# A change to a kernel

A Trainium2 kernel in raw Bass for eight cores. Each change is traced through the code before it is run; then its result is given, and at the end why.

## The inputs

The reference program's inputs, by name, type and shape, before any split over the cores:

~~~text
x: float32 [8, 64, 512]
ctx_1024: float32 [8, 1024, 256]
L0_xattn_Wq: float32 [512, 2048]
L0_xattn_Wk: float32 [256, 2048]
L0_xattn_Wv: float32 [256, 2048]
L0_xattn_Wo: float32 [2048, 512]
L0_xattn_gq: float32 [128]
L0_xattn_gk: float32 [128]
L0_attn_W_in: float32 [512, 512]
L0_attn_W_gate: float32 [2048, 512]
L0_attn_b_gate: float32 [2048]
L0_attn_rms_w: float32 [128]
L0_attn_W_out: float32 [512, 512]
L0_ffn_attn_norm_w: float32 [512]
L0_ffn_q_w: float32 [2048, 512]
L0_ffn_k_w: float32 [512, 512]
L0_ffn_v_w: float32 [512, 512]
L0_ffn_o_w: float32 [512, 2048]
L0_ffn_q_norm_w: float32 [128]
L0_ffn_k_norm_w: float32 [128]
L0_ffn_ffn_norm_w: float32 [512]
L0_ffn_gate_w: float32 [8, 512]
L0_ffn_wg: float32 [8, 352, 512]
L0_ffn_wu: float32 [8, 352, 512]
L0_ffn_wd: float32 [8, 512, 352]
L1_xattn_Wq: float32 [512, 512]
L1_xattn_bq: float32 [512]
L1_xattn_Wk: float32 [256, 512]
L1_xattn_bk: float32 [512]
L1_xattn_Wv: float32 [256, 512]
L1_xattn_bv: float32 [512]
L1_xattn_Wkv_dca: float32 [256, 1024]
L1_xattn_bkv_dca: float32 [1024]
L1_xattn_qn_w: float32 [32]
L1_xattn_qn_b: float32 [32]
L1_xattn_kn_w: float32 [32]
L1_xattn_kn_b: float32 [32]
L1_xattn_kn_dca_w: float32 [32]
L1_xattn_kn_dca_b: float32 [32]
L1_xattn_Wo: float32 [512, 512]
L1_xattn_bo: float32 [512]
L1_attn_wq: float32 [512, 512]
L1_attn_bq: float32 [512]
L1_attn_wk: float32 [512, 512]
L1_attn_bk: float32 [512]
L1_attn_wv: float32 [512, 512]
L1_attn_bv: float32 [512]
L1_attn_wo: float32 [512, 512]
L1_attn_bo: float32 [512]
L1_ffn_ln_w: float32 [512]
L1_ffn_ln_b: float32 [512]
L1_ffn_W1: float32 [2048, 512]
L1_ffn_b1: float32 [2048]
L1_ffn_W2: float32 [512, 2048]
L1_ffn_b2: float32 [512]
~~~

## The kernel

This version passes the check below. Parts that the changes do not touch are left out, as marked.

~~~python
from contextlib import ExitStack
import concourse.bass as bass
import numpy as np
from concourse import mybir
F32 = mybir.dt.float32
F32R = mybir.dt.float32r
BF16 = mybir.dt.bfloat16
I32 = mybir.dt.int32
ALU = mybir.AluOpType
ACT = mybir.ActivationFunctionType
AX = mybir.AxisListType
CORES = 8
P = 128
T, D = 64, 512
FC = D // P
KEYS, C = 1024, 256
KT, CC = KEYS // P, C // P
H = 16
PAIRS = H // 2
HD0, HD1 = 128, 32
N0, N1 = H * HD0, H * HD1
NG = N0 // 512
RING = 4
QUARTERS = 4
HG = 512 // HD0
DCA = 16
G = 4
NH = 4
E, I = 8, 352
IH = I // 2
IC, IR = 4, I // 4
SLOTS, EARLY = 5, 3
DH = D // 2
LOWEST = -3.0e38
THIRD_ORDER = 3.0 / 8.0
MXB = 32
ROUNDER = 1.5 * 2.0 ** 23
PARTS, PART = 8, 4 * D
PART_SLOTS = 3
HF = 4 * D // 2
EARLY_VALUES = 2
HC = H // 4
(B_ATT0, B_CELL, B_CAUSAL, B_EXPERTS, B_ATT1, B_LINEAR, B_MX) = range(7)
class Steps:
    def __init__(self, sem):
        self.sem, self.n = sem, 0
    def link(self, eng, ins):
        self.n += 1
        ins.then_inc(self.sem, 1)
        eng.wait_ge(self.sem, self.n)
class Kit:
    def __init__(self, nc, dram):
        self.nc, self.dram = nc, dram
        self.buf, self.loaded = {}, {}
        self.sems, self.used, self.spent = [], set(), []
        self.dve = Steps(nc.alloc_semaphore("dve_step"))
    def sem(self, name):
        self.sems.append(self.nc.alloc_semaphore(name))
        return self.sems[-1]
    def close(self):
        self.spent = self.sems + [self.loaded.pop(name) for name in sorted(self.used)]
        self.sems, self.used = [], set()
    def clear_spent(self):
        self.nc.clear_and_free_semaphores(self.spent)
        self.spent = []
    def ps(self, name, shape, ctx, dt=F32):
        return ctx.enter_context(self.nc.psum_tensor("ps_" + name, shape, dt))
    def load(self, sp, name, src=None, dst=None, as_name=None):
        key = as_name or name
        self.loaded[key] = self.nc.alloc_semaphore("loaded_" + key)
        sp.dma_start(self.buf[name][:] if dst is None else dst,
                     self.dram[name] if src is None else src).then_inc(self.loaded[key], 16)
    def arrived(self, eng, *names):
        for name in names:
            self.used.add(name)
            eng.wait_ge(self.loaded[name], 16)
def place(k, ctx, buffers):
    nc = k.nc
    base, top = -(-nc.sbuf_base // 64) * 64, nc.sbuf_top
    ctx.enter_context(nc.sbuf_tensor("sb_all", [P, (top - base) // 4 - 16], F32))
    size_of = {F32: 4, F32R: 4, BF16: 2}
    sizes = {b[0]: -(-int(np.prod(b[1][1:])) * size_of[b[2]] // 64) * 64 for b in buffers}
    def addresses(order):
        placed, at_of = [], {}
        for name, _, _, first, last in sorted(buffers, key=order):
            at = base
            for low, high in sorted((low, high) for low, high, f, l in placed if f <= last and first <= l):
                if at + sizes[name] <= low:
                    break
                at = max(at, high)
            placed.append((at, at + sizes[name], first, last))
            at_of[name] = at
        return max(high for _, high, _, _ in placed), at_of
# ... lines 94 to 237 left out
def shared_rooms(k):
# ... lines 239 to 267 left out
    b["l0a_w_in"], b["l0a_w_out"] = [b["l0x_fold_room"][:, i * 2048:(i + 1) * 2048].rearrange("p (f n) -> p f n", f=FC) for i in range(2)]
def wait(eng, sem, value):
    if value > 0:
        eng.wait_ge(sem, value)
def rsqrt(k, dve, y, v, t):
    nv, link = k.nc.vector, k.dve.link
    column = len(v.shape) == 2 and v.shape[1] == 1
    def weigh():
        if column:
            link(dve, nv.tensor_scalar(t, y, v, y, ALU.mult, ALU.mult))
        else:
            link(dve, nv.tensor_tensor(t, y, y, ALU.mult))
            link(dve, nv.tensor_tensor(t, t, v, ALU.mult))
# ... lines 281 to 289 left out
    nv, link = k.nc.vector, k.dve.link
# ... lines 291 to 304 left out
    nv, link = k.nc.vector, k.dve.link
    small = k.buf["ln_small"]
    parts, stats, v, t, inverse, both = small[:, 0:6], small[:, 6:8], small[:, 8:9], small[:, 9:10], small[:, 10:11], small[:, 11:12]
# ... lines 308 to 317 left out
def products(pe, out, pairs):
    for n, (lhsT, rhs) in enumerate(pairs):
        last = pe.matmul(out, lhsT, rhs, start=(n == 0), stop=(n == len(pairs) - 1))
    return last
def split_pairs(a, b):
    return [(a[0], b[0]), (a[0], b[1]), (a[1], b[0])]
def keep_warm(k, pe, bank, n):
    ident = k.buf["ident"][:]
    for _ in range(n):
        pe.matmul(bank[:, 0:2 * P], ident, ident.unsqueeze(1).to_broadcast([P, 2, P]), start=True, stop=True)
def tokens_to_features(k, pe, out, xn):
    for f in range(FC):
        last = pe.transpose(out[:, f * T:(f + 1) * T], xn[:, f * P:(f + 1) * P], k.buf["ident"][0:T, 0:T])
    return last
def packed(pe, out, x, weight, n, first, width):
    for c in range(n):
        for half in range(2):
            part = weight[c] if isinstance(weight, list) else weight[:, c]
            last = pe.matmul(out[half * T:(half + 1) * T, :], x[:, c, :], part[:, first[half]:first[half] + width],
                             start=(c == 0), stop=(c == n - 1))
    return last
def output_rows(pe, bank, x, weight, n):
    return packed(pe, bank[:, 0:DH], x, weight, n, (0, DH), DH)
def add_rows(nv, x, bank):
    for half in range(2):
        last = nv.tensor_tensor(x[:, half * DH:(half + 1) * DH], x[:, half * DH:(half + 1) * DH], bank[half * T:(half + 1) * T, 0:DH], ALU.add)
    return last
def turn(k, pe, out, rows, n):
    for i in range(n):
        last = pe.transpose(out[:, i * P:(i + 1) * P], rows[:, i * P:(i + 1) * P], k.buf["ident"][:])
    return last
def halves_first(t):
    return t.rearrange("p (a j) t -> p j a t", a=2)
def flat(bank):
    return bank[:, 0:FC * T].rearrange("p (f n) -> p f n", f=FC)
def attend0_block(k):
    nc, b = k.nc, k.buf
    with ExitStack() as ctx:
# ... lines 356 to 360 left out
        S = lambda what: k.sem("att0_" + what)
# ... lines 362 to 367 left out
        scores_done, scaled, maxed, top_turned, top_ready, top_read, spread = (
            S("scores_done"), S("scaled"), S("maxed"), S("top_turned"), S("top_ready"), S("top_read"), S("spread"))
# ... lines 370 to 372 left out
        z, zmax, top, rk = b["att0_z"], b["att0_zmax"], b["att0_top"], b["rk0"]
# ... lines 374 to 377 left out
        def keys_of(part, c, t):
            return part[:, t // 2, c, (t % 2) * P:(t % 2 + 1) * P]
        def slot(half, t):
            return ps[:, 4 + t % 4, :] if half == 0 else ps[:, t % 2, :]
        with nc.Block() as block:
            @block.sync
            def _(sp):
                def load_ctx(q):
                    k.load(sp, "ctxT", k.dram["ctxT_parts"][q], b["ctxT"][:, q], f"ctxT_quarter{q}")
                def load_weights(g):
                    k.load(sp, "l0x_wk", k.dram["l0x_wk"][g], b["l0x_wk"][:, g], f"l0x_wk{g}")
                def load(*names):
                    for name in names:
                        k.load(sp, name, dst=b[name])
# ... lines 392 to 413 left out
            def _(pool):
# ... lines 415 to 424 left out
                for half in range(2):
                    for t in range(1, KT):
                        pool.wait_ge(exp_done, half * KT + t + 1)
                        wait(pool, added, half * (KT - 1) + t - 1)
                        before = z[:, half, 0, :] if t == 1 else zmax[:, half, :]
                        ng.tensor_tensor(zmax[:, half, :], before, z[:, half, t, :], ALU.add).then_inc(added, 1)
            @block.tensor
            def _(pe):
                def key_norms(n):
                    g, t = divmod(n, KT)
                    if t == 0:
                        pe.wait_ge(weights_split, g + 1)
                    if g == 0 and t % 2 == 0:
                        pe.wait_ge(ctx_split, t // 2 + 1)
                    wait(pe, squared, n - RING + 1)
                    pairs = []
                    for c in range(CC):
                        pairs += split_pairs([keys_of(x, c, t) for x in (th, tl)], [x[:, g % 2, c, :] for x in (wh, wl)])
                    products(pe, ps[:, n % RING, :], pairs).then_inc(keys_done, 1)
                def scores(half, t):
                    if half == 0:
                        wait(pe, scaled, t - 3)
                    else:
                        wait(pe, scaled, KT + t - 1 if t > 1 else 0)
                    pairs = []
                    for c in range(CC):
                        pairs += split_pairs([keys_of(x, c, t) for x in (th, tl)], [x[:, half, c, :] for x in (b["rows0_hi"], b["rows0_lo"])])
                    products(pe, slot(half, t), pairs).then_inc(scores_done, 1)
                def turn_max(half):
                    pe.wait_ge(maxed, (half + 1) * (KT - 1))
                    wait(pe, top_read, half)
                    turn(k, pe, ps_top, zmax[:, half, :], 4).then_inc(top_turned, 1)
                def spread_max(half):
                    pe.wait_ge(top_ready, half + 1)
                    for i in range(4):
                        last = pe.matmul(ps_max[half][:, i * P:(i + 1) * P], top[:, half, i:i + 1].to_broadcast([P, P]), b["ident"][:], start=True, stop=True)
                    last.then_inc(spread, 1)
                def weigh(half, t):
                    pe.wait_ge(exp_done, half * KT + t + 1)
                    for c in range(CC):
                        last = pe.matmul(out_banks[half][:, c, :], b["ctxK"][:, t, c * P:(c + 1) * P], z[:, half, t, :], start=(t == 0), stop=(t == KT - 1))
                    if t == KT - 1:
                        last.then_inc(means_done, 1)
                def add_up(half):
                    pe.wait_ge(added, (half + 1) * (KT - 1))
                    wait(pe, sums_read, half)
                    for i in range(4):
                        last = pe.matmul(ps_sum[:, 4 * half + i:4 * half + i + 1], zmax[:, half, i * P:(i + 1) * P], b["ones"][:], start=True, stop=True)
                    last.then_inc(sums_done, 1)
                for n in range(units):
# ... lines 475 to 489 left out
                    if n == 20:
                        k.arrived(pe, "l0x_wkT")
                        for half in range(2):
                            pe.wait_ge(qT_ready, 2 if half else 1)
                            for c in range(CC):
                                for i in range(8):
# ... lines 496 to 522 left out
            def _(act):
                activation = nc.scalar.activation
                def high_ctx(q):
                    k.arrived(act, f"ctxT_quarter{q}")
                    activation(th[:, q], b["ctxT"][:, q], ACT.Identity).then_inc(ctx_high, 1)
                def high_w(g):
                    k.arrived(act, f"l0x_wk{g}")
                    wait(act, keys_done, KT * (g - 1))
                    activation(wh[:, g % 2], b["l0x_wk"][:, g], ACT.Identity).then_inc(weights_high, 1)
                high_ctx(0)
# ... lines 533 to 536 left out
                for n in range(units):
                    act.wait_ge(keys_done, n + 1)
                    wait(act, summed, n - RING + 1)
                    activation(b["kn_squares"][:, n % RING, :], ps[:, n % RING, :], ACT.Square).then_inc(squared, 1)
                    if n in (KT, 2 * KT):
# ... lines 542 to 558 left out
                def exponentials(half, t):
                    act.wait_ge(lowered, half * KT + t + 1)
                    activation(z[:, half, t, :], z[:, half, t, :], ACT.Exp).then_inc(exp_done, 1)
# ... lines 562 to 571 left out
            def _(dve):
                nv, link = nc.vector, k.dve.link
                def low_ctx(q):
                    dve.wait_ge(ctx_high, q + 1)
                    nv.tensor_tensor(tl[:, q], b["ctxT"][:, q], th[:, q].bitcast(F32), ALU.subtract).then_inc(ctx_split, 1)
                def add_squares(n):
                    g, t = divmod(n, KT)
                    dve.wait_ge(squared, n + 1)
                    nv.tensor_reduce(b["kn_ss"][:, t, HG * g:HG * (g + 1)],
                                     b["kn_squares"][:, n % RING, :].rearrange("p (h d) -> p h d", d=HD0), AX.X, ALU.add).then_inc(summed, 1)
                def key_roots(g):
                    dve.wait_ge(summed, KT * (g + 1))
                    v, y, tmp = [x[:, :, HG * g:HG * (g + 1)] for x in (b["kn_ss"], rk, b["kn_root"])]
                    link(dve, nv.tensor_scalar(v, v, 1.0 / HD0, 1e-5, ALU.mult, ALU.add))
                    rsqrt(k, dve, y, v, tmp)
                def scale_scores(half, t):
                    dve.wait_ge(scores_done, half * KT + t + 1)
                    nv.tensor_tensor(in_heads(z[:, half, t, :]), in_heads(slot(half, t)),
                                     rk[:, t, 8 * half:8 * half + 8].unsqueeze(2).to_broadcast([P, 8, T]), ALU.mult).then_inc(scaled, 1)
                    if t:
                        dve.wait_ge(scaled, half * KT + t + 1)
                        wait(dve, maxed, half * (KT - 1) + t - 1)
                        before = z[:, half, 0, :] if t == 1 else zmax[:, half, :]
                        nv.tensor_tensor(zmax[:, half, :], before, z[:, half, t, :], ALU.max).then_inc(maxed, 1)
                def read_top(half):
                    dve.wait_ge(top_turned, half + 1)
                    nv.tensor_reduce(top[:, half, :], ps_top.rearrange("p (i n) -> p i n", i=4), AX.X, ALU.max).then_inc(top_ready, 1)
                    dve.wait_ge(top_ready, half + 1)
                    dve.sem_inc(top_read, 1)
                def lower(half, t):
                    if t == 0:
                        dve.wait_ge(spread, half + 1)
                    nv.tensor_tensor(z[:, half, t, :], z[:, half, t, :], ps_max[half], ALU.subtract).then_inc(lowered, 1)
                def shares(half):
                    dve.wait_ge(sums_done, half + 1)
                    link(dve, nv.reciprocal(share[:, 4 * half:4 * half + 4], ps_sum[:, 4 * half:4 * half + 4]))
                    dve.sem_inc(sums_read, 1)
# ... lines 609 to 656 left out
def cell_block(k):
    nc, b = k.nc, k.buf
    with ExitStack() as ctx:
# ... lines 660 to 665 left out
        S = lambda what: k.sem("cell_" + what)
# ... lines 667 to 676 left out
            def _(sp):
                for name in ("l1x_wk", "l1x_bk", "l0f_aux", "l0f_gate_w"):
                    k.load(sp, name)
                for i in range(2):
                    k.load(sp, "l0f_wqk", k.dram["l0f_wqk"][:, 2 * i:2 * i + 2, :],
                           b[f"wqk_room{i}"][:].rearrange("p (f n) -> p f n", f=2), f"l0f_wqk{i}")
                k.load(sp, "l0f_wv", dst=b["l0f_wv"])
                for name in ("l1x_ctx_dca", "l1x_wdk", "l1x_bk_dca", "l1x_norm_vecs"):
                    k.load(sp, name)
                sp.wait_ge(out_done, 1)
                k.load(sp, "l0f_wo", dst=b["l0f_wo"])
                load_expert(k, sp, 0)
            @block.gpsimd
            def _(pool):
                k.clear_spent()
# ... lines 692 to 811 left out
def load_expert(k, sp, e):
    slot = e % SLOTS
    k.load(sp, "l0f_up", k.dram["l0f_up"][e], k.buf[f"l0f_up{slot}"][:], f"up{e}")
    k.load(sp, "l0f_down", k.dram["l0f_down"][e], k.buf[f"l0f_down{slot}"][:], f"down{e}")
def load_part(k, sp, i):
    k.load(sp, "l1f_part", k.dram["l1f_w"][i], k.buf[f"l1f_part{i % PART_SLOTS}"][:], f"part{i}")
def exponents(k, dve, i):
    nv, link = k.nc.vector, k.dve.link
    top, inverse = [k.buf[f"l1f_{what}{i % 2}"] for what in ("part_top", "part_inverse")]
    raw = k.buf[f"l1f_part{i % PART_SLOTS}"]
    k.arrived(dve, f"part{i}")
    link(dve, nv.tensor_reduce(top[:], in_blocks(raw[:]), AX.X, ALU.max, apply_absolute_value=True))
    link(dve, nv.tensor_scalar(top[:], top[:], 2.0 ** -120, None, ALU.max))
    link(dve, nv.tensor_scalar(top[:].bitcast(I32), top[:].bitcast(I32), 0x7F800000, None, ALU.bitwise_and))
    return nv.tensor_scalar(inverse[:].bitcast(I32), top[:].bitcast(I32), -1.0, float(260 << 23), ALU.mult, ALU.add)
def block_scale(k, i, out):
    return k.nc.vector.tensor_scalar(out, k.buf[f"l1f_part_top{i % 2}"][:], -2.0 ** -6, None, ALU.mult)
class PartSteps:
    def __init__(self, k):
        self.rounders_ready, self.exps_ready, self.scaled, self.shifted, self.rounded = (
            k.sem("part_" + what) for what in ("rounders_ready", "exps_ready", "scaled", "shifted", "rounded"))
def part_of(k, i):
    return k.buf[f"l1f_part{i % PART_SLOTS}"][:]
def scale_part(k, pool, steps, i):
    pool.wait_ge(steps.exps_ready, i + 1)
    inverse = k.buf[f"l1f_part_inverse{i % 2}"][:].unsqueeze(2).to_broadcast([P, PART // MXB, MXB])
    k.nc.gpsimd.tensor_tensor(in_blocks(part_of(k, i)), in_blocks(part_of(k, i)), inverse, ALU.mult).then_inc(steps.scaled, 1)
def round_part(k, act, steps, i):
    raw, rounders = part_of(k, i), k.buf["l1f_rounders"]
    act.wait_ge(steps.rounders_ready, 2)
    act.wait_ge(steps.scaled, i + 1)
    k.nc.scalar.activation(raw, raw, ACT.Identity, bias=rounders[:, 0:1]).then_inc(steps.shifted, 1)
    act.wait_ge(steps.shifted, i + 1)
    k.nc.scalar.activation(raw, raw, ACT.Relu, bias=rounders[:, 1:2], scale=-1.0).then_inc(steps.rounded, 1)
def causal_block(k, steps):
    nc, b = k.nc, k.buf
    A = H + G
    R = A // 2
    with ExitStack() as ctx:
# ... lines 851 to 854 left out
        S = lambda what: k.sem("l0f_" + what)
# ... lines 856 to 878 left out
        with nc.Block() as block:
            @block.sync
            def _(sp):
                for e in range(1, EARLY):
                    load_expert(k, sp, e)
                for i in range(2):
                    load_part(k, sp, i)
                sp.wait_ge(qk_done, 3)
                for e in range(EARLY, SLOTS):
                    load_expert(k, sp, e)
                sp.wait_ge(v_done, 1)
                load_part(k, sp, 2)
            @block.gpsimd
            def _(pool):
                ng = nc.gpsimd
                swap, mask, before = b["l0f_swap"], b["l0f_mask"], b["l0f_before"]
                k.clear_spent()
                ng.memset(apart[:], 0.0).then_inc(apart_zeroed, 1)
                ng.memset(swap[:], 0.0).then_inc(zeroed, 1)
                ng.memset(mask[:], 0.0).then_inc(zeroed, 1)
                ng.memset(before[:], 1.0).then_inc(zeroed, 1)
                pool.wait_ge(zeroed, 3)
                for n, base in enumerate((64, -64)):
# ... lines 902 to 904 left out
                for n, half in enumerate((mask[0:T, :], mask[T:, :])):
                    ng.affine_select(out=half, in_=half, compare_op=ALU.is_ge, fill=LOWEST, base=0,
                                     pattern=[[-1, T]], channel_multiplier=1).then_inc(const_ready, 1)
                    pool.wait_ge(const_ready, n + 3)
                ng.affine_select(out=before[:], in_=before[:], compare_op=ALU.is_ge, fill=0.0, base=-1,
                                 pattern=[[1, E], [-1, E]], channel_multiplier=0).then_inc(const_ready, 1)
                for n, (first, last) in enumerate(parts):
# ... lines 912 to 1060 left out
def quantise(k, dve, x, out, y, small):
    nv, link = k.nc.vector, k.dve.link
    p, n = x.shape[0], x.shape[1]
    top, inverse = small[0:p, 0, 0:n], small[0:p, 1, 0:n]
    over = lambda v: v.unsqueeze(2).to_broadcast([p, n, MXB])
    link(dve, nv.tensor_reduce(top, x, AX.X, ALU.max, apply_absolute_value=True))
    link(dve, nv.tensor_scalar(top, top, 2.0 ** -120, None, ALU.max))
    link(dve, nv.tensor_scalar(top.bitcast(I32), top.bitcast(I32), 0x7F800000, None, ALU.bitwise_and))
    link(dve, nv.tensor_scalar(inverse.bitcast(I32), top.bitcast(I32), -1.0, float(260 << 23), ALU.mult, ALU.add))
# ... lines 1070 to 1073 left out
def in_blocks(v):
    return v.rearrange("p (n m) -> p n m", m=MXB)
def experts_block(k, steps):
    nc, b = k.nc, k.buf
    with ExitStack() as ctx:
# ... lines 1079 to 1084 left out
        S = lambda what: k.sem("moe_" + what)
# ... lines 1086 to 1100 left out
        with nc.Block() as block:
            @block.sync
            def _(sp):
                def part(i):
                    wait(sp, part_done, i - PART_SLOTS + 1)
                    load_part(k, sp, i)
                k.load(sp, "ctxT1", k.dram["ctxT"])
# ... lines 1108 to 1119 left out
            def _(pool):
                k.clear_spent()
                for i in range(2, PARTS):
                    scale_part(k, pool, steps, i)
                pool.wait_ge(rk_ready, 1)
                for t in range(0, KT // 2, 2):
                    normalise_keys(k, t).then_inc(keys_normed, 1)
            @block.tensor
            def _(pe):
                def up(e):
                    k.arrived(pe, f"up{e}")
                    wait(pe, inner_ready, e - 1)
                    packed(pe, ps_u[:, e % 2, 0:I], b["l0f_h2T"], up_cols(e), FC, (0, I), I).then_inc(up_done, 1)
                def turn_inner(e):
                    pe.wait_ge(inner_ready, e + 1)
                    wait(pe, innerT_ready, e)
                    for j in range(2):
                        last = pe.transpose(ps_i[0:IR, e % 2, j * P:(j + 1) * P], inner[:, e % 2, j * IR:(j + 1) * IR], b["ident"][:])
                    last.then_inc(inner_turned, 1)
                def down(e):
                    k.arrived(pe, f"down{e}")
                    pe.wait_ge(innerT_ready, e + 1)
                    for c in range(IC):
                        for half in range(2):
                            last = pe.matmul(ps_d[half * T:(half + 1) * T, 0:DH], innerT[:, e % 2, c % 2, (c // 2) * T:(c // 2 + 1) * T],
                                             down_rows(e)[:, c, half * DH:(half + 1) * DH], start=(e == 0 and c == 0), stop=(e == E - 1 and c == IC - 1))
                    last.then_inc(down_done, 1)
                def turn_part(i):
                    pe.wait_ge(part_done, i + 1)
                    wait(pe, stored, i)
                    for r in range(4):
                        for c in range(4):
                            dst = ps_w[:, c, r, :] if i < 4 else ps_w[:, r, c, :]
                            last = pe.transpose(dst, quant[i % 2][:, (4 * r + c) * P:(4 * r + c + 1) * P], ident16[:])
                    last.then_inc(turned, 1)
                def keys(t):
                    if t == 0:
                        k.arrived(pe, "ctxT1")
                        pe.wait_ge(route_shifted, 1)
                    wait(pe, keys_stored, t)
                    products(pe, ps_l[:], [(b["ctxT1"][:, c, t * P:(t + 1) * P], b["l1x_wk"][:, c, :]) for c in range(CC)]).then_inc(keys_done, 1)
                k.arrived(pe, "l0f_gate_w")
# ... lines 1162 to 1179 left out
            def _(act):
                activation = nc.scalar.activation
                def store_part(i):
                    act.wait_ge(turned, i + 1)
                    if i < 4:
                        dst, src = w1T[:, :, i * D:(i + 1) * D], ps_w[:].rearrange("p c r n -> p c (r n)")
                    else:
                        dst, src = w2T[:, :, (i - 4) * P:(i - 3) * P], ps_w[:].rearrange("p r c n -> p (r c) n")
                    activation(dst, src, ACT.Identity).then_inc(stored, 1)
                activation(ident16[:], b["ident"][:], ACT.Identity).then_inc(ident_copied, 1)
                def square_keys(t):
                    act.wait_ge(keys_stored, t + 1)
                    wait(act, keys_summed, t)
                    activation(b["l1x_squares"][:], b["l1x_keys"][:, t, :], ACT.Square).then_inc(keys_squared, 1)
                def up_tanh(e):
                    act.wait_ge(up_done, e + 1)
                    wait(act, inner_turned, e - 1)
                    activation(inner[:, e % 2], ps_u[:, e % 2, 0:IH], ACT.Tanh, scale=0.5).then_inc(tanh_done, 1)
                act.wait_ge(route_shifted, 1)
                activation(b["l0f_route"][:, 0], b["l0f_route"][:, 0], ACT.Exp).then_inc(route_exp, 1)
                up_tanh(0)
                for e in range(E):
                    if e + 1 < E:
                        up_tanh(e + 1)
                    act.wait_ge(inner_turned, e + 1)
                    wait(act, down_done, e - 1)
                    activation(innerT[:, e % 2], ps_i[0:IR, e % 2, 0:2 * P].rearrange("p (j n) -> p j n", j=2), ACT.Identity).then_inc(innerT_ready, 1)
                    if e:
# ... lines 1208 to 1219 left out
            def _(dve):
                nv, link = nc.vector, k.dve.link
                def finish(i):
                    dve.wait_ge(steps.rounded, i + 1)
                    wait(dve, scale_ready, i - 1)
                    wait(dve, turned, i - 1)
                    nv.scalar_tensor_tensor(in_blocks(quant[i % 2][:]), in_blocks(part_of(k, i)), -127.0, over(scales[i % 2]), ALU.add, ALU.mult).then_inc(part_done, 1)
                for i in range(2):
# ... lines 1228 to 1251 left out
                def store_keys(t):
                    dve.wait_ge(keys_done, t + 1)
                    nv.tensor_tensor(b["l1x_keys"][:, t, :], ps_l[:], b["l1x_bk"][:], ALU.add).then_inc(keys_stored, 1)
                def sum_keys(t):
                    dve.wait_ge(keys_squared, t + 1)
                    sum_squares(k, t).then_inc(keys_summed, 1)
# ... lines 1258 to 1282 left out
def value_rows(k, pe, out, t):
    return products(pe, out, [(k.buf["ctxT1"][:, c, t * P:(t + 1) * P], k.buf["l1x_wv"][:, c, :]) for c in range(CC)])
def sum_squares(k, t):
    return k.nc.vector.tensor_reduce(k.buf["l1x_ss"][:, t, :], k.buf["l1x_squares"][:].rearrange("p (h d) -> p h d", d=HD1), AX.X, ALU.add)
def key_scales(k, dve, tiles, scratch):
    ss, rk = k.buf["l1x_ss"], k.buf["l1x_rk"]
    k.dve.link(dve, k.nc.vector.tensor_scalar(ss[:, tiles], ss[:, tiles], 1.0 / HD1, 1e-6, ALU.mult, ALU.add))
    rsqrt(k, dve, rk[:, tiles], ss[:, tiles], scratch[:, tiles])
def normalise_keys(k, t):
    view = k.buf["l1x_keys"][:, t:t + 2, :].rearrange("p t (h d) -> p (t h) d", d=HD1)
    scale = k.buf["l1x_rk"][:, t:t + 2, :].rearrange("p t h -> p (t h)").unsqueeze(2).to_broadcast([P, 2 * H, HD1])
    return k.nc.gpsimd.tensor_tensor(view, view, scale, ALU.mult)
def centre_heads(k, dve, x, tmp, small, eps):
    nv, link = k.nc.vector, k.dve.link
    p, n, d = x.shape
    mean, var = [small[0:p, i, 0:n] for i in range(2)]
    link(dve, nv.tensor_reduce(mean, x, AX.X, ALU.add))
    link(dve, nv.tensor_scalar(mean, mean, 1.0 / d, None, ALU.mult))
    link(dve, nv.tensor_tensor(x, x, mean.unsqueeze(2).to_broadcast([p, n, d]), ALU.subtract))
    link(dve, nv.tensor_tensor(tmp, x, x, ALU.mult))
    link(dve, nv.tensor_reduce(var, tmp, AX.X, ALU.add))
    link(dve, nv.tensor_scalar(var, var, 1.0 / d, eps, ALU.mult, ALU.add))
def scale_heads(k, dve, x, small):
    p, n, d = x.shape
    var, y, t = [small[0:p, i, 0:n] for i in range(1, 4)]
    rsqrt(k, dve, y, var, t)
    k.dve.link(dve, k.nc.vector.tensor_tensor(x, x, y.unsqueeze(2).to_broadcast([p, n, d]), ALU.mult))
def attend1_block(k):
    nc, b = k.nc, k.buf
    with ExitStack() as ctx:
# ... lines 1313 to 1321 left out
        S = lambda what: k.sem("l1x_" + what)
# ... lines 1323 to 1327 left out
        dca_scores, dca_shifted, dca_exp, dca_prob, pT_done, pT_ready, d_done, own_ready = (
            S("dca_scores"), S("dca_shifted"), S("dca_exp"), S("dca_prob"), S("dca_pT_done"), S("dca_pT_ready"), S("d_done"), S("own_ready"))
        scores_done, copied, maxed, top_turned, top_read, top_ready, spread = (
            S("scores_done"), S("copied"), S("maxed"), S("top_turned"), S("top_read"), S("top_ready"), S("spread"))
        lowered, exp_done, values_done, added, sums_done = S("lowered"), S("exp_done"), S("values_done"), S("added"), S("sums_done")
        q, a, tmp, small, apart, prob = b["l1x_q"], b["l1x_a"], b["l1x_tmp"], b["l1x_small"], b["l1x_keys_apart"], b["l1x_prob"]
        keys, keyT, values, rows, z, zmax = b["l1x_keys"], b["l1x_keyT"], b["l1x_values"], b["l1x_rows_apart"], b["l1x_z"], b["l1x_zmax"]
        top, total, share = b["l1x_top"], b["l1x_zmax"], b["l1x_share"]
        own, heads = b["l1x_own_heads"], b["l1x_heads"]
        qn_w, qn_b, kn_w = [b["l1x_norm_vecs"][:, i, :].unsqueeze(1).to_broadcast([P, PAIRS, HD1]) for i in range(3)]
        order = list(range(1, KT)) + [0]
        first_late = KT // 2
        cut = lambda t: slice(t * P, (t + 1) * P)
        in_heads = lambda v: v.rearrange("p (c j n) -> p c j n", c=2, j=4)
        turned = lambda bank: bank[:, 0:DH].rearrange("p (j a t) -> p j a t", j=2, a=2)
        def rows_part(j):
            part = slice(HD1 * j, HD1 * (j + 1))
            return halves_first(rows[part, :, j, :]), turned(ps_a[part])
        def slot(half, i):
            banks = score_banks[half]
            return ps[:, banks[i % len(banks)], :]
        with nc.Block() as block:
            @block.sync
            def _(sp):
                for name in ("l1x_bo", "l1x_wo", "l1a_vecs", "l1a_own", "l1a_bo", "l1a_wk", "l1a_wv"):
                    k.load(sp, name)
            @block.gpsimd
            def _(pool):
# ... lines 1356 to 1361 left out
                pool.wait_ge(rk_ready, 1)
                pool.wait_ge(q_ready, 1)
                for t in range(KT // 2, KT, 2):
                    normalise_keys(k, t).then_inc(normed, 1)
                for half, many in enumerate((KT, first_late)):
                    for i in range(1, many):
                        pool.wait_ge(exp_done, half * KT + i + 1)
                        wait(pool, added, half * (KT - 1) + i - 1)
                        first = z[:, half, order[0], :] if i == 1 else total[:, half, :]
                        ng.tensor_tensor(total[:, half, :], first, z[:, half, order[i], :], ALU.add).then_inc(added, 1)
            @block.tensor
            def _(pe):
                def values_of(n):
                    if n > 2:
                        pe.wait_ge(v_stored, n)
                    value_rows(k, pe, ps[:, value_banks[n], :], EARLY_VALUES + n).then_inc(v_done, 1)
                def turn_keys(i):
                    t = order[i]
                    if t >= KT // 2:
                        pe.wait_ge(normed, (t - KT // 2) // 2 + 1)
                    wait(pe, keyT_ready, i - 1)
                    turn(k, pe, ps[:, 4 + i % 2, :], keys[:, t, :], HC).then_inc(keyT_done, 1)
                def scores(half, i):
                    t, n = order[i], half * KT + i
                    if half == 0:
                        pe.wait_ge(keyT_ready, i + 1)
                        wait(pe, copied, i - 1)
                    else:
                        wait(pe, copied, KT - 1 + i if i < 2 else KT + i - 2)
                    for c in range(2):
                        last = pe.matmul(slot(half, i)[:, c * 256:(c + 1) * 256], keyT[:, 2 * half + c, cut(t)],
                                         rows[:, 2 * half + c].rearrange("p j n -> p (j n)"), start=True, stop=True)
                    last.then_inc(scores_done, 1)
                def turn_max(half):
                    pe.wait_ge(maxed, (half + 1) * (KT - 1))
                    wait(pe, top_read, half)
                    turn(k, pe, ps_top, zmax[:, half, :], 4).then_inc(top_turned, 1)
                def spread_max(half):
                    pe.wait_ge(top_ready, half + 1)
                    for i in range(4):
                        last = pe.matmul(ps_max[half][:, cut(i)], top[:, half, i:i + 1].to_broadcast([P, P]), b["ident"][:], start=True, stop=True)
                    last.then_inc(spread, 1)
                def weigh(half, i):
                    t = order[i]
                    pe.wait_ge(exp_done, half * KT + i + 1)
                    for c in range(2):
                        for j in range(4):
                            h = 8 * half + 4 * c + j
                            last = pe.matmul(out_banks[half][HD1 * j:HD1 * (j + 1), c, 0:T], values[:, t, h * HD1:(h + 1) * HD1],
                                             in_heads(z[:, half, t, :])[:, c, j], start=(i == 0), stop=(i == KT - 1), tile_position=(0, HD1 * j))
                    if i == KT - 1:
                        last.then_inc(values_done, 1)
                def add_up(half, part, first, final):
                    for c in range(2):
                        for j in range(4):
                            last = pe.matmul(sum_cols[half][HD1 * j:HD1 * (j + 1), c, :], b["ones"][:].to_broadcast([P, HD1]),
                                             in_heads(part)[:, c, j], start=first, stop=final, tile_position=(0, HD1 * j))
                    if final:
                        last.then_inc(sums_done, 1)
# ... lines 1421 to 1446 left out
                        last.then_inc(dca_scores, 1)
                    if i < 3:
                        values_of(3 + i)
                    if i == 4:
                        pe.wait_ge(dv_ready, 1)
                        pe.wait_ge(dca_prob, 1)
                        for side in range(2):
                            last = pe.transpose(ps_dca[:, side * T:(side + 1) * T], prob[:, 8 * side:8 * side + 8, :].rearrange("p h n -> p (h n)"),
                                                b["ident"][0:T, 0:T])
                        last.then_inc(pT_done, 1)
                    if i == 6:
                        pe.wait_ge(pT_ready, 1)
                        pe.wait_ge(v_stored, KT - EARLY_VALUES)
                        for hc in range(HC):
                            last = pe.matmul(ps_d[:, hc * T:(hc + 1) * T], b["l1x_dca_values"][:, hc * P:(hc + 1) * P], b["l1x_dca_pT"][:, hc // 2, :],
                                             start=True, stop=True)
                        last.then_inc(d_done, 1)
                scores(1, 0)
                turn_max(0)
                scores(1, 1)
                spread_max(0)
                pe.wait_ge(own_ready, 1)
                for i in range(2, KT):
                    scores(1, i)
                    weigh(0, i - 2)
                turn_max(1)
                weigh(0, KT - 2)
                weigh(0, KT - 1)
                spread_max(1)
                for i in range(KT):
                    weigh(1, i)
                    if i >= first_late:
                        add_up(1, z[:, 1, order[i], :], i == first_late, False)
                    if i == 5:
                        pe.wait_ge(added, KT - 1)
                        add_up(0, total[:, 0, :], True, True)
                pe.wait_ge(added, KT - 1 + first_late - 1)
                add_up(1, total[:, 1, :], False, True)
            @block.scalar
            def _(act):
                activation = nc.scalar.activation
                def store_values(n):
                    act.wait_ge(v_done, n + 1)
                    activation(values[:, EARLY_VALUES + n, :], ps[:, value_banks[n], :], ACT.Identity).then_inc(v_stored, 1)
                def store_keys(i):
                    act.wait_ge(keyT_done, i + 1)
                    activation(keyT[:, :, cut(order[i])], ps[:, 4 + i % 2, :].rearrange("p (c n) -> p c n", c=HC), ACT.Identity).then_inc(keyT_ready, 1)
                def copy_scores(half, i):
                    act.wait_ge(scores_done, half * KT + i + 1)
                    bias = mask[:, 0:1] if order[i] == 0 else 0.0
                    activation(z[:, half, order[i], :], slot(half, i), ACT.Identity, bias=bias).then_inc(copied, 1)
                def exponentials(half, i):
                    act.wait_ge(lowered, half * KT + i + 1)
                    activation(z[:, half, order[i], :], z[:, half, order[i], :], ACT.Exp, scale=HD1 ** -0.5).then_inc(exp_done, 1)
                act.wait_ge(xT_done, 1)
                activation(b["xT"][:], flat(ps_x), ACT.Identity).then_inc(xT_ready, 1)
# ... lines 1503 to 1517 left out
                        store_keys(i + 2)
                    if i < 3:
                        store_values(3 + i)
                    if i == 2:
                        act.wait_ge(dca_shifted, 1)
                        activation(prob[:], prob[:], ACT.Exp, scale=HD1 ** -0.5).then_inc(dca_exp, 1)
                    if i == 5:
                        act.wait_ge(pT_done, 1)
                        activation(b["l1x_dca_pT"][:], ps_dca[:, 0:2 * T].rearrange("p (a n) -> p a n", a=2), ACT.Identity).then_inc(pT_ready, 1)
                for i in range(KT):
                    if i > 1:
                        exponentials(0, i - 2)
                    copy_scores(1, i)
                for i in range(KT - 2, KT):
                    exponentials(0, i)
                for i in range(KT):
                    exponentials(1, i)
            @block.vector
            def _(dve):
                nv, link = nc.vector, k.dve.link
                by_head = lambda t: t.rearrange("p (h d) -> p h d", d=HD1)
                qh, ah, th = by_head(q[:]), by_head(a[:]), by_head(tmp[:])
                biases = b["l1x_v_biases"]
                def highest(half, i):
                    dve.wait_ge(copied, half * KT + i + 1)
                    wait(dve, maxed, half * (KT - 1) + i - 1)
                    before = z[:, half, order[0], :] if i == 1 else zmax[:, half, :]
                    nv.tensor_tensor(zmax[:, half, :], z[:, half, order[i], :], before, ALU.max).then_inc(maxed, 1)
                def read_top(half):
                    dve.wait_ge(top_turned, half + 1)
                    nv.tensor_reduce(top[:, half, :], ps_top.rearrange("p (i n) -> p i n", i=4), AX.X, ALU.max).then_inc(top_ready, 1)
                    dve.wait_ge(top_ready, half + 1)
                    dve.sem_inc(top_read, 1)
                def lower(half, i):
                    if i == 0:
                        dve.wait_ge(spread, half + 1)
                    nv.tensor_tensor(z[:, half, order[i], :], z[:, half, order[i], :], ps_max[half], ALU.subtract).then_inc(lowered, 1)
                def join(half):
                    dve.wait_ge(values_done, half + 1)
                    dve.wait_ge(sums_done, half + 1)
                    mine = heads[:, 2 * half:2 * half + 2, :]
                    link(dve, nv.reciprocal(share[:, half], sum_cols[half]))
                    link(dve, nv.tensor_tensor(mine, out_banks[half][:, :, 0:T], share[:, half], ALU.mult))
                    nv.tensor_tensor(mine, mine, own[:, 2 * half:2 * half + 2, :], ALU.add)
                link(dve, sum_squares(k, KT - 1))
                key_scales(k, dve, slice(KT // 2, KT), b["l1x_rk_late"])
                dve.sem_inc(rk_ready, 1)
                k.arrived(dve, "l1x_own", "l1x_v_biases", "l1x_bq")
                dve.wait_ge(q_done, 1)
                link(dve, nv.tensor_tensor(q[:], ps_q[:, 0:DH], b["l1x_bq"][:], ALU.add))
                centre_heads(k, dve, qh, th, small, 1e-6)
                scale_heads(k, dve, qh, small)
                link(dve, nv.tensor_tensor(qh, qh, qn_w, ALU.mult))
                nv.tensor_tensor(qh, qh, qn_b, ALU.add).then_inc(q_ready, 1)
                dve.wait_ge(q_ready, 1)
                nv.tensor_tensor(ah, qh, kn_w, ALU.mult).then_inc(a_ready, 1)
                dve.wait_ge(zeroed, 1)
                dve.wait_ge(aT_done, 1)
                for j in range(2, 4):
                    last = nv.tensor_copy(*rows_part(j))
                last.then_inc(rows_ready, 1)
                dve.wait_ge(dv_done, 1)
                nv.tensor_tensor(by_head(b["l1x_dca_values"][:]), by_head(ps_dca), b["l1x_own"][:].unsqueeze(2).to_broadcast([P, H, HD1]),
                                 ALU.mult).then_inc(dv_ready, 1)
                nv.tensor_tensor(biases[:, 0, :], biases[:, 0, :], biases[:, 1, :], ALU.add)
                over = lambda v: v.unsqueeze(2).to_broadcast([T, H, DCA])
                sc = ps_q[0:T, 0:H * DCA].rearrange("p (h n) -> p h n", n=DCA)
                dve.wait_ge(dca_scores, 1)
                link(dve, nv.reduce_max(small[0:T, 1, :], sc, AX.X))
                nv.tensor_tensor(prob[:], sc, over(small[0:T, 1, :]), ALU.subtract).then_inc(dca_shifted, 1)
                for i in range(1, KT):
                    highest(0, i)
                    if i == 3:
                        dve.wait_ge(dca_exp, 1)
                        link(dve, nv.reduce_sum(small[0:T, 2, :], prob[:], AX.X))
                        link(dve, nv.reciprocal(small[0:T, 3, :], small[0:T, 2, :]))
                        nv.tensor_tensor(prob[:], prob[:], over(small[0:T, 3, :]), ALU.mult).then_inc(dca_prob, 1)
                dve.wait_ge(d_done, 1)
                nv.tensor_tensor(own[:], flat(ps_d), biases[:, 0, :].unsqueeze(2).to_broadcast([P, FC, T]), ALU.add).then_inc(own_ready, 1)
                read_top(0)
                highest(1, 1)
                for i in range(2, KT):
                    lower(0, i - 2)
                    highest(1, i)
                lower(0, KT - 2)
                lower(0, KT - 1)
                read_top(1)
                for i in range(KT):
                    lower(1, i)
                join(0)
                join(1)
def linear_block(k):
    nc, b = k.nc, k.buf
    VW = P + 4
    with ExitStack() as ctx:
        ps_o = k.ps("lin_o", [P, 512], ctx)
        ps_v = k.ps("lin_v", [P, 512], ctx)
        ps_d = k.ps("lin_d", [P, 512], ctx)
        ps_q = k.ps("lin_q", [P, 512], ctx)
        ps_x = k.ps("lin_x", [P, 512], ctx)
        ps_k = k.ps("lin_k", [P, 512], ctx)
        ps_kv = k.ps("lin_kv", [P, 2, 512], ctx)
        S = lambda what: k.sem("lin_" + what)
        out_done = S("out_done")
        xn_ready, xT_done, xT_ready = S("xn_ready"), S("xT_done"), S("xT_ready")
        k_done, v_done, q_done, k_biased, k_low, k_exp, keys_ready = S("k_done"), S("v_done"), S("q_done"), S("k_biased"), S("k_low"), S("k_exp"), S("keys_ready")
        ones_ready, values_ready, q_biased, q_low, q_exp, q_ready, qT_done, qT_ready = (
            S("ones_ready"), S("values_ready"), S("q_biased"), S("q_low"), S("q_exp"), S("q_ready"), S("qT_done"), S("qT_ready"))
        kv_done, kv_ready, qkv_done, attended = S("kv_done"), S("kv_ready"), S("qkv_done"), S("attended")
        heads, keys, keys_exp, values, kv, rows = b["l1x_heads"], b["l1a_keys"], b["l1a_keys_exp"], b["l1a_values"], b["l1a_kv"], b["l1a_rows"]
        queries, queries_exp, qT = b["l1a_queries"], b["l1a_queries_exp"], b["l1a_qT"]
        bq, bk, bv = [b["l1a_vecs"][:, i, :] for i in range(3)]
        with nc.Block() as block:
            @block.sync
            def _(sp):
                for name in ("l1a_wq", "l1a_wo", "l1f_vecs", "l1f_b1"):
                    k.load(sp, name)
            @block.gpsimd
            def _(pool):
                k.clear_spent()
                nc.gpsimd.memset(values[:, :, P:], 1.0).then_inc(ones_ready, 1)
# ... lines 1639 to 1686 left out
            def _(dve):
# ... lines 1688 to 1705 left out
                dve.wait_ge(k_exp, 1)
                nv.scalar_tensor_tensor(keys[:], keys[:], 0.0, keys_exp[:], ALU.max, ALU.add).then_inc(keys_ready, 1)
                dve.wait_ge(ones_ready, 1)
                dve.wait_ge(v_done, 1)
                in_chunks = lambda v: v.rearrange("p (c n) -> p c n", c=2)
                nv.tensor_tensor(values[:, :, 0:P], in_chunks(ps_v[:, 0:DH]), in_chunks(bv), ALU.add).then_inc(values_ready, 1)
                dve.wait_ge(q_exp, 1)
                nv.scalar_tensor_tensor(queries[:], queries[:], 0.0, queries_exp[:], ALU.max, ALU.add).then_inc(q_ready, 1)
                dve.wait_ge(kv_done, 1)
                nv.tensor_tensor(kv[:].rearrange("p (a c) n -> p a c n", a=2), ps_kv[:, :, 0:2 * VW].rearrange("p a (c n) -> p a c n", n=VW),
# ... lines 1716 to 1727 left out
def mx_block(k):
    nc, b = k.nc, k.buf
    with ExitStack() as ctx:
# ... lines 1731 to 1735 left out
        S = lambda what: k.sem("l1f_" + what)
# ... lines 1737 to 1746 left out
            def _(sp):
                sp.wait_ge(x_ready, 1)
                sp.dma_start(k.dram["out"], b["x"][:]).then_inc(x_stored, 16)
                sp.wait_ge(x_stored, 16)
# ... lines 1751 to 1840 left out
def chunks(w):
    n = w.shape[0] // P
    return np.ascontiguousarray(w.reshape(n, P, -1).transpose(1, 0, 2))
def along(v, rows=P):
    return np.ascontiguousarray(np.broadcast_to(v.reshape(1, -1), (rows, v.size)))
def parities(w, width):
    return np.ascontiguousarray(w.reshape(w.shape[0], -1, 2, width).transpose(0, 2, 1, 3)).reshape(w.shape)
def halves(v):
    return np.ascontiguousarray(np.repeat(v.reshape(2, -1), T, axis=0))
def turns():
    freqs = (np.float32(1.0) / np.float32(1000000.0) ** (np.arange(0, HD0, 2, dtype=np.float32) / np.float32(HD0))).astype(np.float32)
    angle = np.outer(np.arange(T, dtype=np.float32), freqs).astype(np.float32)
    return np.cos(angle).astype(np.float32), np.sin(angle).astype(np.float32)
def lay_out(a):
# ... lines 1855 to 1860 left out
    shared = {
# ... lines 1862 to 1874 left out
        "l0f_aux": np.concatenate([chunked("L0_ffn_attn_norm_w"), chunked("L0_ffn_ffn_norm_w"), g["L0_ffn_q_norm_w"].reshape(P, 1),
                                   g["L0_ffn_k_norm_w"].reshape(P, 1), np.tile(cos.T, (2, 1)), np.concatenate([-sin.T, sin.T])], 1),
# ... lines 1877 to 1918 left out
def kernel(**inputs):
    import concourse.bacc as bacc
    from concourse.bass_utils import run_bass_kernel_spmd as run
    shared, own = lay_out(inputs)
    nc = bacc.Bacc("TRN2", target_bir_lowering=False, num_devices=CORES)
    dram = {name: nc.dram_tensor("in_" + name, a.shape, mybir.dt.from_np(a.dtype), kind="ExternalInput").ap()
            for name, a in {**shared, **own[0]}.items()}
    dram["out"] = nc.dram_tensor("out_x", (T, D), F32, kind="ExternalOutput").ap()
    build(nc, dram)
    maps = [{"in_" + name: a for name, a in {**shared, **mine}.items()} for mine in own]
    results = run(nc, maps, core_ids=list(range(CORES))).results
    return np.stack([np.asarray(r["out_x"]).reshape(T, D) for r in results])
~~~

## The check

Each version is built for the chip and then run in the instruction-level simulator with its race detector on. The run must end, and the outputs must be finite and agree with the reference within bounds. A version can fail by a data race, a semaphore race, a deadlock, NaN or inf, wrong values, a read of memory that it has not written, or a refusal by the build. The simulator fills memory that was never written with NaN and refuses most reads of bytes that still belong to an earlier tile.

## Change 1, to the kernel above

~~~diff
--- before.py
+++ after.py
@@ -1542,7 +1542,8 @@
                     dve.wait_ge(copied, half * KT + i + 1)
                     wait(dve, maxed, half * (KT - 1) + i - 1)
                     before = z[:, half, order[0], :] if i == 1 else zmax[:, half, :]
-                    nv.tensor_tensor(zmax[:, half, :], z[:, half, order[i], :], before, ALU.max).then_inc(maxed, 1)
+                    fresh = slot(half, i) if order[i] else z[:, half, 0, :]
+                    nv.tensor_tensor(zmax[:, half, :], fresh, before, ALU.max).then_inc(maxed, 1)
                 def read_top(half):
                     dve.wait_ge(top_turned, half + 1)
                     nv.tensor_reduce(top[:, half, :], ps_top.rearrange("p (i n) -> p i n", i=4), AX.X, ALU.max).then_inc(top_ready, 1)
@@ -1595,12 +1596,12 @@
                 dve.wait_ge(d_done, 1)
                 nv.tensor_tensor(own[:], flat(ps_d), biases[:, 0, :].unsqueeze(2).to_broadcast([P, FC, T]), ALU.add).then_inc(own_ready, 1)
                 read_top(0)
-                highest(1, 1)
-                for i in range(2, KT):
-                    lower(0, i - 2)
+                lower(0, 0)
+                lower(0, 1)
+                for i in range(1, KT):
                     highest(1, i)
-                lower(0, KT - 2)
-                lower(0, KT - 1)
+                    if i + 1 < KT:
+                        lower(0, i + 1)
                 read_top(1)
                 for i in range(KT):
                     lower(1, i)
~~~

### Trace

1. The diff, hunk by hunk.
   - Hunk 1, in `highest` of `attend1_block`: the new name `fresh` is `slot(half, i)`, a PSUM bank `ps[:, banks[i % len(banks)], :]`, when `order[i]` is nonzero, else `z[:, half, 0, :]`. It replaces the SBUF read `z[:, half, order[i], :]`. Semaphores `copied` and `maxed` keep their values.
   - Hunk 2, the vector program after `read_top(0)`: `lower(0, 0)` and `lower(0, 1)` now come before `highest(1, 1)`. The loop then runs `highest(1, i)` followed by `lower(0, i + 1)` for i = 1 to 7, with no `lower` at i = 7. It touches `spread`, `lowered`, `copied`, `maxed`, `z` and `zmax`.

2. Is the new operand legal and does it hold the right numbers? `order` is `[1, 2, ..., 7, 0]`, so `fresh` is PSUM for i = 1 to 6 and SBUF `z[:, half, 0, :]` for i = 7. The second input `before` is `z` or `zmax`, both SBUF. The Trainium skill, under "PSUM — Partial Sum Buffer", allows a VectorE instruction at most one tensor input from PSUM, and this has exactly one. For values, `copy_scores` applies `ACT.Identity` with bias 0.0 wherever `order[i]` is not 0, so the bank holds what the copy holds. The masked tile, `order[7] == 0`, is still read from its biased copy. Shape `[P, 512]` matches. Values and legality close here.

3. Does the vector read collide with the scalar read of the same scores? `highest` has `dve.wait_ge(copied, half * KT + i + 1)`, and `copy_scores(half, i)` increments `copied` on the activation itself. For half 0, i = 1 the wait is 2, met once ACT finished tile 1. ACT and DVE therefore do not overlap on that tile's contents. This pair closes on that wait.

4. Who may rewrite the bank after that? The writer is PE in `scores`:
   - half 0: `pe.wait_ge(keyT_ready, i + 1)` and `wait(pe, copied, i - 1)`;
   - half 1: `wait(pe, copied, KT - 1 + i if i < 2 else KT + i - 2)`.
   The definition of `score_banks` is left out. The waits show its shape. At half 0, i = 3, the wait is `copied >= 2`, the copy of i = 1, so tile 3 reuses the bank of tile 1: two banks. At half 1, i = 0 waits for 7 and i = 1 for 8, the copies of (0, 6) and (0, 7), so those two banks are taken again. At half 1, i = 3 waits for 9, the copy of (1, 0), and i = 4 waits for 10, the copy of (1, 1): three banks in turn.
   All these waits count `copied`, which only ACT increments. In the old code ACT was the only reader of the slot, so `copied` was sufficient. No wait in `scores` counts `maxed`.

5. Does another wait order PE behind `highest`? Half 0, first trips: `highest(0, 1)` reads `slot(0, 1)` after `copied >= 2`. `scores(0, 3)` writes it after `copied >= 2` and `keyT_ready >= 4`. `keyT_ready` comes from ACT `store_keys`. ACT's wait on `dca_shifted` is met by the vector instruction just in front of `highest(0, 1)`, so it says nothing of `highest(0, 1)` itself. Part of PE's loop is left out (lines 1421 to 1446), so this pair alone is not fully visible.
   At i = 4 PE has `pe.wait_ge(dca_prob, 1)`, which DVE raises after issuing `highest(0, 3)`. The links there wait on later DVE work, and this helps tiles up to 3 only. At i = 6 the waits are `pT_ready` and `v_stored`, both from ACT.

6. End of half 0, where the printed code is complete from `scores(1, 0)` on. `scores(1, 0)` waits for `copied >= 7`. `highest(0, 6)` waits for `copied >= 7` too and reads `slot(0, 6)`, the bank inferred for (1, 0). `turn_max(0)`, with `pe.wait_ge(maxed, 7)`, comes only after `scores(1, 0)` is issued. The next wait that would cover it, `own_ready`, comes after `scores(1, 1)`. Thus the DVE read and the PE write are released by the same increment, with nothing between them. The suspicion holds.

7. Middle of half 1. `highest(1, 1)` reads `slot(1, 1)` after `copied >= 10`. `scores(1, 4)` writes the same bank after `copied >= 10`. In front of it PE did `weigh(0, 1)`, needing `exp_done >= 2`, hence `lowered >= 2`. DVE issues `lower(0, 0)` and `lower(0, 1)` before `highest(1, 1)`, so lowered = 2 does not show that `highest(1, 1)` ran. `lowered` = 3 would, but that is needed first by `weigh(0, 2)`, issued after `scores(1, 4)`. The same offset holds at i = 5: `scores(1, 5)` follows `weigh(0, 2)`, lowered 3, while `highest(1, 2)` precedes only `lower(0, 3)`, lowered 4. The reorder of hunk 2 opens this gap on each trip to i = 7, where `scores(1, 7)` meets `highest(1, 4)`.
   The skill's PSUM page says that a TensorE write and a VectorE read of one bank and quadrant together is a collision error, and asks for a semaphore guard per bank. None exists.

8. Could hunk 2 deadlock? `lower(0, 0)` needs `spread >= 1`. PE reaches `spread_max(0)` after `scores(1, 1)` (`copied >= 8`), and `turn_max(0)` has its `maxed >= 7` before `read_top(0)`. `highest(1, 7)` needs `copied >= 16`, whose ACT copy sits behind `exponentials(0, 5)`, `lowered >= 6`; DVE has raised 8 by then. `highest(1, 2)` needs `copied >= 11`, behind `exponentials(0, 0)`, `lowered >= 1`; 3 raised. No cycle.

9. Are `lower` counts and shared bytes right? The order is lower 0, 1, then 2 to 7: eight increments, in tile order. `total` is `l1x_zmax`, which Pool writes for half 0 after `exp_done >= 2`. That follows `spread`, which follows `read_top(0)` and the turn of `zmax[:, 0]`; `highest(1, i)` uses the other half. For half 1, Pool starts after `lower(1, ...)`, itself after `read_top(1)`. `highest(1, i)` still chains on `maxed`. These close.

10. Weighing. Legality, values and progress hold. The fault is the moved read: `copied` frees the score bank for PE while DVE still reads it in `highest`. It arises at (0, 1) against `scores(0, 3)` as far as printed, and on printed lines at (0, 6) against `scores(1, 0)` and (1, 1) against `scores(1, 4)`. Wrong maxima would only shift the softmax, so the unordered PSUM accesses are what a race detector meets first. The remaining doubt is the unseen `score_banks`, whose size is read off the waits. Forecast: a data race on a PSUM score bank.

Verdict before the run: it fails with a data race (chance of passing: 4 in 100).

### Result

The version failed with a data race.

~~~text
PsumBankConflict: PSUM bank conflict (core 0): PE WRITE(ps_l1x) and the earlier DVE READ(ps_l1x) both use PSUM bank 1, partitions 0-31, and nothing orders them: the earlier instruction is DVE instruction #458 and engine PE is only synchronized with DVE instructions through #453.
Prior Instruction I-3548 : DVE TensorTensor wait:S[l1x_copied]>=2 out=[dt.float32@sb_l1x_zmax_156_set:[[1024, 128], [1, 512]]] in=[dt.float32@ps_l1x_set+512:[[4096, 128], [1, 512]], dt.float32@sb_l1x_z_155_set+512:[[8192, 128], [1, 512]]] op=AluOpType.max  update:S[l1x_maxed]++1
Current Instruction I-3073 :  PE Matmult wait:S[l1x_copied]>=2 out=[dt.float32@ps_l1x_set+512:[[4096, 128], [1, 256]]] in=[dt.float32@sb_l1x_rows_apart_150_set:[[1024, 128], [1, 256]], dt.float32@sb_l1x_keyT_144_set+512:[[4096, 128], [1, 128]]] start_tensor_calc=True stop_tensor_calc=True tile_size=(128, 128) tile_position=(0, 0) 
~~~

## Trying a fix

Steps 4 to 7 found this fault. DVE instruction #458 is `highest(0, 1)`; the PE write is `scores(0, 3)`, also released by `copied` >= 2, on bank 1. PE must also wait for `maxed`, there and in half 1. `highest(0, 1)` moves ahead of the DCA waits, since the place of `dca_scores` is left out.

~~~diff
--- before.py
+++ after.py
@@ -1387,6 +1387,8 @@
                         pe.wait_ge(keyT_ready, i + 1)
                         wait(pe, copied, i - 1)
+                        wait(pe, maxed, i - 2)
                     else:
                         wait(pe, copied, KT - 1 + i if i < 2 else KT + i - 2)
+                        wait(pe, maxed, KT + i - 4 if i > 2 else KT - 2)
                     for c in range(2):
                         last = pe.matmul(slot(half, i)[:, c * 256:(c + 1) * 256], keyT[:, 2 * half + c, cut(t)],
@@ -1578,4 +1580,5 @@
                     last = nv.tensor_copy(*rows_part(j))
                 last.then_inc(rows_ready, 1)
+                highest(0, 1)
                 dve.wait_ge(dv_done, 1)
                 nv.tensor_tensor(by_head(b["l1x_dca_values"][:]), by_head(ps_dca), b["l1x_own"][:].unsqueeze(2).to_broadcast([P, H, HD1]),
@@ -1587,5 +1590,5 @@
                 link(dve, nv.reduce_max(small[0:T, 1, :], sc, AX.X))
                 nv.tensor_tensor(prob[:], sc, over(small[0:T, 1, :]), ALU.subtract).then_inc(dca_shifted, 1)
-                for i in range(1, KT):
+                for i in range(2, KT):
                     highest(0, i)
                     if i == 3:
~~~

In half 0, `scores(0, i)` waits for `highest(0, i - 2)`; in half 1, `scores(1, 0)` waits for `highest(0, 6)` and later ones for `highest(1, i - 3)`. Those reads need only copies of scores already issued. The new risk is a deadlock through left-out lines: `highest(0, 2)` still follows `dca_scores`, which likely comes before `scores(0, 4)`. A score bank shared in some other way is the smaller risk, so a pass is likely. Chance of passing: 88 in 100.

The patched version passed the check.

The run confirms that the two `maxed` waits cure the fault, though not on a chip, which was not tried. In the kernel before the change PE could rewrite a bank while DVE read the copy in `z`; with the waits it may not rewrite a bank that DVE still reads. The move of `highest(0, 1)` rests on left-out lines and was not tested alone. "Those reads need only copies" is false: `highest(0, 4)` follows `dca_exp`, `highest(1, 1)` follows `spread`. "later ones" holds from i = 4: `scores(1, 1)` to `scores(1, 3)` add no order beyond `turn_max(0)`.

## Why change 1 failed

The deciding rule is that of the Trainium skill's page "PSUM — Partial Sum Buffer": accesses by two engines to one bank and quadrant need a semaphore between them. Before the change DVE read the copy in `z`, so ACT was the score slot's only reader and `copied` sufficed. By that page a TensorE write overlapping a VectorE read raises a collision error and can return wrong data to the reader. The reader here is DVE, so it is the maxima that could be wrong.

The trace in hindsight. Step 4 decided it: no wait in `scores` counts `maxed`. Step 5 named the reported pair.

One false detail is in step 6: "The next wait that would cover it, `own_ready`, comes after `scores(1, 1)`". `turn_max(0)` stands before `scores(1, 1)`, and its `maxed` >= 7 already covers `highest(0, 6)`. It still comes after the write of `scores(1, 0)`, so the gap there remains. In step 10, "would only shift the softmax" is too strong: a maximum that is far off can make the exponentials overflow or all vanish.

The two-bank reading of half 0 was inferred with `score_banks` left out; the result settles it for tiles 1 and 3, as well as step 5's doubt about unseen PE lines. The three-bank reading of half 1 stays an inference, and no run reported the pairs of steps 6 and 7; the `maxed` waits of the patched version cover them.

To carry over. When a consumer is moved from an SBUF copy to the PSUM bank itself, check that each reuse of the bank is ordered after the new reader's completion, by its own wait or by an earlier one, and not only after the old copier's.
